# A change to a kernel

A Trainium2 kernel in raw Bass. Each change is traced through the code before it is run; then its result is given, and at the end why.

## The inputs

The reference program's inputs, by name, type and shape:

~~~text
x: float32 [625, 512]
src: int32 [10625]
dst: int32 [10625]
edge_type_3: int32 [10625]
node_type_3: int32 [625]
L0_gnn_W_rel: float32 [3, 512, 512]
L0_gnn_b_rel: float32 [3, 512]
L0_gnn_W_self: float32 [3, 512, 512]
L0_gnn_b_self: float32 [3, 512]
L0_mix_Wqkv: float32 [1536, 512]
L0_mix_temperature: float32 [8, 1, 1]
L0_mix_Wproj: float32 [512, 512]
L0_mix_bproj: float32 [512]
L0_ffn_switch_w: float32 [16, 512]
L0_ffn_switch_b: float32 [16]
L0_ffn_expert_w: float32 [16, 512, 512]
L0_ffn_expert_b: float32 [16, 512]
~~~

## The kernel

This version passes the check below. Parts that the changes do not touch are left out, as marked.

~~~python
import concourse.bass as bass
from concourse import mybir
from contextlib import ExitStack
def gps_layer_kernel(
    nc: bass.Bass,
    x: bass.AP,
    src: bass.AP,
    dst: bass.AP,
    edge_type: bass.AP,
    node_type: bass.AP,
    W_rel: bass.AP,
    b_rel: bass.AP,
    W_self: bass.AP,
    b_self: bass.AP,
    Wqkv: bass.AP,
    temperature: bass.AP,
    Wproj: bass.AP,
    bproj: bass.AP,
    switch_w: bass.AP,
    switch_b: bass.AP,
    expert_w: bass.AP,
    expert_b: bass.AP,
    out: bass.AP,
):
    F32, F16, I32, U32 = mybir.dt.float32, mybir.dt.float16, mybir.dt.int32, mybir.dt.uint32
    ALU = mybir.AluOpType
    ACT = mybir.ActivationFunctionType
    AX = mybir.AxisListType
    P = 128
    N, D = x.shape
    NE = src.shape[0]
    R = W_rel.shape[0]
    NTY = W_self.shape[0]
    H = temperature.shape[0]
    DH = D // H
    EX = switch_w.shape[0]
    CAP = int(1.2 * N / EX)
    NT = (N + P - 1) // P
    TAIL = N - (NT - 1) * P
    NP = NT * P
    KC = D // P
    HP = D // P
    EPS = 1e-5
    WS = 256.0
    RS = 1.0 / WS
    WIN = 32
    NW = NP // WIN
    WT = NW // NT
    J = 5
    GE = J * P
    NG = -(-NE // GE)
    NG += NG % 2
    EPAD = NG * GE
    EC = 85
    EP = NE // EC
    assert EP * EC == NE and EP <= P and NE + GE <= EPAD
    NOKEY = 5000.0
    CS = 48
    HALF = 64
    NBT = EX // 2
    EH = EX // 2
    assert CAP <= CS and EH * CS <= D
    OOB = 100000
    ctx = ExitStack()
    with ctx:
        def sb(name, shape, dt):
            return ctx.enter_context(nc.sbuf_tensor(name, shape, dt))
        def sem(name):
            return ctx.enter_context(nc.semaphore(name))
        NSTAGE, NSPLIT = 3, 4
        x_sb = sb("x_sb", [P, NT, D], F32)
# ... lines 72 to 81 left out
        qnT = early[:, 7680:10240].rearrange("p (g n) -> p g n", g=HP)
# ... lines 83 to 88 left out
        NY = 4
# ... lines 90 to 92 left out
        Pm = xs[:, 0:HP, :]
# ... lines 94 to 98 left out
            .rearrange("p (k e c) -> p k e c", k=KC, e=EX)
        attnT = sb("attnT", [P, HP, P], F32)
        ksumB = xs[:, NT - 1, :]
        k_sum = xs[:, NT - 2, :]
        pre = at_sb[:].rearrange("p t n -> p (t n)").bitcast(F32)
        edges = pre[:, 0:4 * EC].bitcast(I32).rearrange("p (a c) -> p a c", a=4)
        ef = pre[:, 4 * EC:8 * EC].rearrange("p (a c) -> p a c", a=4)
        cmp = pre[:, 8 * EC:10 * EC].rearrange("p (a c) -> p a c", a=2)
        padk = pre[0:1, 10 * EC:10 * EC + EPAD - NE]
        ident = sb("ident", [P, P], F32)
        onesf = sb("onesf", [P, P], F32)
        ones16 = sb("ones16", [P, P], F16)
        tri16 = sb("tri16", [P, P], F16)
        iota_s = sb("iota_s", [P, EX * CS], F16)
        iota_d = sb("iota_d", [P, R, NP], F16)
        iota_e = sb("iota_e", [P, EX], F32)
        sel_rel = sb("sel_rel", [P, R, P], F16)
        sel_row = sb("sel_row", [P, NTY + 1, P], F16)
        brow = sb("brow", [P, D], F32)
        brow_hi = sb("brow_hi", [P, D], F16)
        brow_lo = sb("brow_lo", [P, D], F16)
        temp = sb("temp", [P, HP], F32)
        swb = sb("swb", [P, EX], F32)
        sw_sb = sb("sw_sb", [EX, D], F32)
        swT = sb("swT", [P, KC, EX], F32)
        cnt = sb("cnt", [P, NW], F32)
        lim = sb("lim", [1, NW + 4], F32)
        num = sb("num", [1, NW], F32)
        limi = sb("limi", [1, NW + 1], I32)
        wkeys = sb("wkeys", [P, NW, 2, J], F32)
        gkeys = sb("gkeys", [P, 2, NG, J], F32)
# ... lines 130 to 142 left out
        tbank = [ctx.enter_context(nc.psum_tensor(f"tbank{i}", [P, KC, P], F32)) for i in range(3)]
        mbank = [ctx.enter_context(nc.psum_tensor(f"mbank{i}", [P, D], F32)) for i in range(3)]
        abank = [ctx.enter_context(nc.psum_tensor(f"abank{i}", [P, D], F32)) for i in range(2)]
        key_dram = nc.dram_tensor("key_scratch", (2, EPAD), F32, kind="Internal").ap()
        owner_dram = nc.dram_tensor("owner_scratch", (NBT * P, 2), F32, kind="Internal").ap()
        EXPERTS = [f"e{e}" for e in range(EX)]
        MATS = ["k", "v", "q", "r0", "p", "r1", "r2", "s0", "s1", "s2"] + EXPERTS
        def turns(m):
            return [("turn", m, kc) for kc in range(KC)]
        def directs(m):
            return [("direct", m, h) for h in range(2)]
        def tiles(kind, *rest):
            return [(kind, *rest, t) for t in range(NT)]
        def weave(main, between):
            done, mixed = 0, []
            for i, task in enumerate(main):
                upto = min(len(between), -(-len(between) * (i + 1) // (len(main) - 1)))
                mixed += [task] + between[done:upto]
                done = upto
            return mixed
        def expert(e):
            return [("ex", e, kc) for kc in range(KC)]
        AHEAD = 9
        V = turns("v")
        TASKS = [("norm", 0)] + turns("k") + [("norm", 1), ("norm", 2), ("x", 0), ("norm", 3), ("norm", 4), ("x", 1)]
# ... lines 168 to 181 left out
        AGGPARTS = 5
        BATCHES = [(0, 2), (2, NT)]
# ... lines 184 to 203 left out
        def dispatch(half):
            return [("dp", half, part, kc) for kc in range(KC) for part in range(2)]
# ... lines 206 to 214 left out
            def __init__(self, banks, name):
                self.banks, self.readers, self.first = banks, [], {}
                self.filled, self.act, self.dve = sem(name + "_filled"), sem(name + "_act"), sem(name + "_dve")
            def add(self, task, readers):
                self.first[task] = len(self.readers)
                self.readers.append(readers)
            def bank(self, task):
                return self.banks[self.first[task] % len(self.banks)]
            def count(self, u, reader):
                return sum(reader in r for r in self.readers[:u + 1])
            def wait_filled(self, eng, task):
                eng.wait_ge(self.filled, self.first[task] + 1)
            def wait_act(self, eng, task):
                eng.wait_ge(self.act, self.count(self.first[task], "A"))
            def wait_free(self, eng, task):
                u = self.first[task] - len(self.banks)
                if u >= 0:
                    self.wait_use(eng, u)
            def wait_emptied(self, eng, task):
                self.wait_use(eng, self.first[task])
            def wait_use(self, eng, u):
                if "D" in self.readers[u]:
                    eng.wait_ge(self.dve, self.count(u, "D"))
                else:
                    eng.wait_ge(self.act, self.count(u, "A"))
        tr, mr = Ring(tbank, "turn"), Ring(mbank, "prod")
        MM_READERS = {"k": "A", "q": "A", "v": "D", "r": "AD", "s": "D"}
        for task in TASKS:
# ... lines 243 to 265 left out
        DIRECT = [task for task in TASKS if task[0] == "direct"]
        place = [(whi[i][:], wlo[i][:]) for i in range(NSPLIT)]
        def kdn(ap):
            return ap.rearrange("p (k n) -> p k n", k=KC)
# ... lines 270 to 277 left out
        PLACE = {"k": 0, "v": 1, "q": 2, "r0": 3, "r1": 0, "r2": 1, "s0": 2, "s1": 3, "s2": 0,
# ... lines 279 to 281 left out
        FREED = {4: ("y", NT - 1), 5: ("y", NT - 1), 6: ("self", NT - 1, NTY - 1), 7: ("agg", NT - 1),
                 8: ("agg", NT - 1)}
        def last_use(m):
            if m[0] == "e":
                return ("ex", int(m[1:]))
            return ("self", NT - 1, int(m[1])) if m[0] == "s" else ("mm", m, NT - 1)
        BEFORE = {}
# ... lines 289 to 295 left out
        s_par = sem("params_in")
        s_const = sem("constants")
# ... lines 298 to 302 left out
        s_lnd = sem("even_tile_normalised")
        s_lna = sem("odd_tile_normalised")
# ... lines 305 to 308 left out
        s_blo = sem("bias_lo")
# ... lines 310 to 317 left out
        s_ohf = sem("onehots_free")
# ... lines 319 to 331 left out
        s_init = sem("owners_cleared")
        s_scat = sem("owners_scattered")
        s_own = sem("owners_in")
        s_bt = sem("token_bias_in")
        s_base = sem("base_ready")
        s_add = [sem(f"results_added{i}") for i in range(NY)]
        s_scaled = sem("results_scaled")
        s_out = sem("stored")
        s_pool = sem("pool_step")
        block = ctx.enter_context(nc.Block())
        def rows(t):
            return TAIL if t == NT - 1 else P
        def stage_of(m):
            return stage[MATS.index(m) % NSTAGE]
        def wait_stage(eng, m):
            i = MATS.index(m)
            eng.wait_ge(s_w[i % NSTAGE], 16 * (i // NSTAGE + (i % NSTAGE > 0)))
        def hi_of(m):
            return place[PLACE[m]][0]
        def lo_of(m):
            return place[PLACE[m]][1]
        def wait_split(eng, m):
            if ("turn", m, KC - 1) in tr.first:
                tr.wait_emptied(eng, ("turn", m, KC - 1))
            else:
                eng.wait_ge(s_dlo, DIRECT.index(("direct", m, 1)) + 1)
        def wait_place(eng, m):
            if BEFORE[m] is not None:
                mr.wait_filled(eng, BEFORE[m])
        def slots_in(task):
            return tr.bank(task)[:].rearrange("p k n -> p (k n)")[:, 0:EH * CS]
        def dispatched(task):
            _, half, part, kc = task
            return bT[:, kc, half * EH:(half + 1) * EH, part * HALF:part * HALF + CS]
        @block.sync
        def _(sp):
            for t in range(NT):
                if t == NT - 1:
                    sp.wait_ge(s_const, 2)
                sp.dma_start(x_sb[0:rows(t), t, :], x[t * P:t * P + rows(t), :]).then_inc(s_x[t], 16)
            source = {"k": Wqkv[D:2 * D], "v": Wqkv[2 * D:3 * D], "q": Wqkv[0:D], "p": Wproj}
            for r in range(R):
# ... lines 374 to 378 left out
            for i, m in enumerate(MATS):
# ... lines 380 to 385 left out
                if m == f"e{EX - 2}":
                    for t in range(NT):
                        sp.wait_ge(s_base, t + 1)
                        sp.dma_start(out[t * P:t * P + rows(t), :], x_sb[0:rows(t), t, :]).then_inc(s_out, 16)
                if i == 0:
                    for kc in range(KC):
# ... lines 392 to 400 left out
        def _(pool):
            steps = [0]
            def link(ins):
                steps[0] += 1
                ins.then_inc(s_pool, 1)
                pool.wait_ge(s_pool, steps[0])
            link(nc.gpsimd.memset(ident[:], 0.0))
            nc.gpsimd.affine_select(out=ident[:], in_=ident[:], compare_op=ALU.not_equal, fill=1.0, base=0,
                                    pattern=[[-1, P]], channel_multiplier=1).then_inc(s_const, 1)
            nc.gpsimd.memset(x_sb[:, NT - 1, :], 0.0).then_inc(s_const, 1)
            link(nc.gpsimd.memset(edges[:, 2, :], 2 ** 20))
            flat = "(p c) -> p c"
            pool.dma_start(edges[0:EP, 1, :], dst.rearrange(flat, c=EC)).then_inc(s_edge, 16)
            pool.dma_start(edges[0:EP - 1, 2, :], dst[1:1 + (EP - 1) * EC].rearrange(flat, c=EC)).then_inc(s_edge, 16)
            pool.dma_start(edges[EP - 1:EP, 2, 0:EC - 1], dst[1 + (EP - 1) * EC:NE].unsqueeze(0)).then_inc(s_edge, 16)
            pool.dma_start(edges[0:EP, 0, :], src.rearrange(flat, c=EC)).then_inc(s_edge, 16)
            pool.dma_start(edges[0:EP, 3, :], edge_type.rearrange(flat, c=EC)).then_inc(s_edge, 16)
            link(nc.gpsimd.memset(brow[:], 0.0))
            link(nc.gpsimd.memset(nt_i[:], 0))
            pool.dma_start(brow[0:R, :], b_rel).then_inc(s_par, 16)
            pool.dma_start(brow[R:R + NTY, :], b_self).then_inc(s_par, 16)
            pool.dma_start(brow[R + NTY:R + NTY + 1, :], bproj.unsqueeze(0)).then_inc(s_par, 16)
            pool.dma_start(nt_i[:, 0:NT - 1], node_type[0:(NT - 1) * P].rearrange("(t p) -> p t", p=P),
                           allow_slow_non_contiguous=True).then_inc(s_par, 16)
            pool.dma_start(nt_i[0:TAIL, NT - 1:NT], node_type[(NT - 1) * P:N].unsqueeze(1)).then_inc(s_par, 16)
            tv = temperature.rearrange("(g h) a b -> h (a b g)", h=2)
            for h in range(2):
                pool.dma_start(temp[h * DH:(h + 1) * DH, :], tv[h:h + 1, :].to_broadcast([DH, HP]),
                               allow_slow_non_contiguous=True).then_inc(s_par, 16)
            pool.dma_start(swb[:], switch_b.unsqueeze(0).to_broadcast([P, EX])).then_inc(s_par, 16)
            pool.dma_start(sw_sb[:], switch_w).then_inc(s_par, 16)
            link(nc.gpsimd.memset(sel_rel[:], 0.0))
            link(nc.gpsimd.memset(sel_row[:], 0.0))
            nc.gpsimd.affine_select(out=sel_rel[:], in_=sel_rel[:], compare_op=ALU.not_equal, fill=WS,
                                    base=-(N - (NT - 1) * P), pattern=[[-1000, R], [1, P]], channel_multiplier=1000)
            nc.gpsimd.affine_select(out=sel_row[:, 0:NTY, :], in_=sel_row[:, 0:NTY, :], compare_op=ALU.not_equal,
                                    fill=WS, base=-R, pattern=[[-1, NTY], [0, P]], channel_multiplier=1)
            nc.gpsimd.affine_select(out=sel_row[:, NTY, :], in_=sel_row[:, NTY, :], compare_op=ALU.not_equal,
                                    fill=RS, base=-R - NTY, pattern=[[0, P]], channel_multiplier=1)
            nc.gpsimd.memset(attnT[:], 0.0)
            nc.gpsimd.memset(onesf[:], 1.0).then_inc(s_const, 1)
            nc.gpsimd.iota(iota_s[:], [[1, EX * CS]], base=0, channel_multiplier=0, allow_small_or_imprecise_dtypes=True)
            nc.gpsimd.iota(iota_d[:], [[NP, R], [1, NP]], base=0, channel_multiplier=0,
                           allow_small_or_imprecise_dtypes=True).then_inc(s_const, 1)
            tr.wait_filled(pool, ("x", NT - 1))
            for t in range(1, NT):
                mr.wait_emptied(pool, ("mm", "k", t))
                link(nc.gpsimd.tensor_tensor(k_sum, k_sb[:, 0, :] if t == 1 else k_sum, k_sb[:, t, :], ALU.add))
            pool.sem_inc(s_ksum, 1)
            nc.gpsimd.iota(iota_e[:], [[1, EX]], base=-EX, channel_multiplier=0,
                           allow_small_or_imprecise_dtypes=True)
            link(nc.gpsimd.memset(ones16[:], 1.0))
            nc.gpsimd.affine_select(out=tri16[:], in_=ones16[:], compare_op=ALU.is_gt, fill=0.0, base=0,
                                    pattern=[[1, P]], channel_multiplier=-1).then_inc(s_const, 1)
            link(nc.gpsimd.memset(padk, NOKEY))
            pool.wait_ge(s_ekey, 1)
            pool.dma_start(key_dram[0, 0:NE].rearrange(flat, c=EC), ef[0:EP, 0, :]).then_inc(s_kst, 16)
            pool.dma_start(key_dram[1, 0:NE].rearrange(flat, c=EC), ef[0:EP, 3, :]).then_inc(s_kst, 16)
            for k in range(2):
                pool.dma_start(key_dram[k:k + 1, NE:EPAD], padk).then_inc(s_kst, 16)
            pool.wait_ge(s_kst, 64)
            for k in range(2):
# ... lines 463 to 465 left out
            with pool.Fori(0, NW) as w:
                start = pool.value_load(limi[0:1, bass.ds(w, 1)], min_val=0, max_val=NE)
                pool.dma_start(wkeys[:, bass.ds(w, 1), :, :].rearrange("p w k j -> p (w k) j"),
                               key_dram[:, bass.ds(start, GE)].rearrange("k (p j) -> p k j", j=J))\
                    .then_inc(s_wk, 16)
            nc.gpsimd.memset(nobody[:], OOB).then_inc(s_const, 1)
            nc.gpsimd.iota(token[:, :, 0].bitcast(I32), [[P, NT]], base=0, channel_multiplier=1)\
                .then_inc(s_const, 1)
            pool.wait_ge(s_const, 7)
            pool.dma_start(owner_dram.rearrange("(i p) c -> p i c", p=P), nobody[:].bitcast(F32))\
                .then_inc(s_init, 16)
            pool.wait_ge(s_init, 16)
            pool.wait_ge(s_slot, len(BATCHES))
            for t in range(NT):
                n = rows(t)
                pool.indirect_dma_start(bias_tok[0:n, t, :], None, expert_b,
                                        bass.IndirectOffsetOnAxis(ap=slots[0:n, 1, t:t + 1].bitcast(U32), axis=0),
                                        bounds_check=EX - 1, oob_is_err=False).then_inc(s_bt, 16)
            for t in range(NT):
                n = rows(t)
# ... lines 486 to 491 left out
            for i in range(NBT):
# ... lines 493 to 495 left out
                pool.indirect_dma_start(out, bass.IndirectOffsetOnAxis(
                    ap=owner[0:HALF + CS, i, 0:1].bitcast(U32), axis=0), yexp[0:HALF + CS, i % NY, :], None, bounds_check=N - 1,
                    oob_is_err=False, compute_op=ALU.add).then_inc(s_add[i % NY], 16)
        @block.tensor
        def _(pe):
            def turn(task, chunks):
                tr.wait_free(pe, task)
                for i, chunk in enumerate(chunks):
                    last = nc.tensor.transpose(tr.bank(task)[:, i, :], chunk, ident[:])
                last.then_inc(tr.filled, 1)
            def row_chunks(rows_of):
                return [rows_of[:, kc * P:(kc + 1) * P] for kc in range(KC)]
            def split_product(bank, m, cols, bias):
                first = True
                for kc in range(KC):
                    a, b = xhi[:, kc, cols], xlo[:, kc, cols]
                    for lhs, rhs in ((a, hi_of(m)), (a, lo_of(m)), (b, hi_of(m))):
                        last = nc.tensor.matmul(bank, lhs, rhs[:, kc, :], start=first, stop=False,
                                                skip_group_check=True)
                        first = False
                if bias is not None:
                    for part in (brow_hi, brow_lo):
                        last = nc.tensor.matmul(bank, bias, part[:], start=False, stop=False, skip_group_check=True)
                return last
            def window(bank, b, first):
                for st in range(NT):
                    for j in range(J):
                        last = nc.tensor.matmul(bank[:, st * R * WIN:(st + 1) * R * WIN],
                                                onehot_s[:, b, j, st * P:(st + 1) * P],
                                                onehot_d[:, b, j, :, :].rearrange("p r d -> p (r d)"),
                                                start=(first and st == 0 and j == 0), stop=False,
                                                skip_group_check=True)
                return last
            def self_product(t, r):
                u = mr.first[("self", 0, r)]
                pe.wait_ge(mr.dve, t * NTY + mr.count(u - 3, "D"))
                split_product(mr.bank(("self", 0, r))[:], f"s{r}", bass.ds(t * P, P), sel_row[:, r, :])\
                    .then_inc(mr.filled, 1)
            pe.wait_ge(s_const, 1)
            for task in TASKS:
                kind, i = task[0], task[-1]
                if kind == "turn":
                    m = task[1]
                    if m == MATS[0]:
                        pe.wait_ge(s_first[i], 16)
                    else:
                        wait_stage(pe, m)
                    turn(task, row_chunks(stage_of(m)[:, i, :]))
                elif kind == "x":
                    pe.wait_ge(s_lna if i % 2 else s_lnd, i // 2 + 1)
                    turn(task, row_chunks(xs[:, i, :]))
                elif kind == "mm":
# ... lines 548 to 550 left out
                    if m == "r0" and i == 0:
                        pe.wait_ge(s_blo, 1)
                        pe.wait_ge(s_const, 3)
                    if i == 0:
                        wait_split(pe, m)
                    if m[0] == "r" and i == NT - 1:
                        bias = sel_rel[:, int(m[1]), :]
                    mr.wait_free(pe, task)
                    split_product(mr.bank(task)[:], m, slice(i * P, (i + 1) * P), bias).then_inc(mr.filled, 1)
                elif kind == "kv":
                    mr.wait_free(pe, task)
                    mr.wait_emptied(pe, ("mm", "k", NT - 1))
                    mr.wait_emptied(pe, ("mm", "v", NT - 1))
                    for g in range(HP):
                        c = slice(g * P, (g + 1) * P)
                        for t in range(NT):
                            last = nc.tensor.matmul(mr.bank(task)[:, c], v_sb[:, t, c], k_sb[:, t, c],
                                                    start=(t == 0), stop=(t == NT - 1))
                    last.then_inc(mr.filled, 1)
                elif kind == "ks":
                    pe.wait_ge(s_const, 3)
                    mr.wait_free(pe, task)
                    pe.wait_ge(s_ksum, 1)
# ... lines 574 to 582 left out
                elif kind == "p":
# ... lines 584 to 586 left out
                    mr.wait_free(pe, task)
                    nc.tensor.matmul(mr.bank(task)[:], attnT[:, i, :], projT[:, i, :], start=True,
                                     stop=True).then_inc(mr.filled, 1)
                elif kind == "y":
                    if i == 0:
                        mr.wait_emptied(pe, ("p", HP - 1))
                        tr.wait_emptied(pe, ("qt", NT - 1))
                    mr.wait_free(pe, task)
                    for g in range(HP):
                        nc.tensor.matmul(mr.bank(task)[:], qnT[:, g, i * P:(i + 1) * P], Pm[:, g, :],
                                         start=(g == 0), stop=False, skip_group_check=True)
                    for part in (brow_hi, brow_lo):
                        last = nc.tensor.matmul(mr.bank(task)[:], sel_row[:, NTY, :], part[:],
                                                start=False, stop=False, skip_group_check=True)
                    last.then_inc(mr.filled, 1)
                elif kind == "ab":
                    for r in range(NTY):
                        wait_split(pe, f"s{r}")
                    pe.wait_ge(s_lim, 1)
                    ordered = pe.value_load(limi[0:1, NW:NW + 1], min_val=0, max_val=1)
                    with pe.If(ordered > 0):
                        with pe.Fori(0, NT) as t:
                            for i in range(WT):
                                if i < NTY:
                                    self_product(t, i)
                                pe.wait_ge(s_abf, t * WT + i + 1)
                                pe.wait_ge(s_oh, t * WT + i + 1)
                                window(abank[i % 2], i % 2, True).then_inc(s_ohf, 1)
                    with pe.Else():
                        with pe.Fori(0, NW // 2) as pair:
                            for b in range(2):
                                pe.wait_ge(s_abf, pair * 2 + b + 1)
                                for o in range(2):
                                    pe.wait_ge(s_oh, (pair * 2 + b) * NG + o + 1)
                                    window(abank[b], o, o == 0).then_inc(s_ohf, 1)
                                with pe.Fori(1, NG // 2) as gp:
                                    for o in range(2):
                                        pe.wait_ge(s_oh, (pair * 2 + b) * NG + gp * 2 + o + 1)
                                        window(abank[b], o, False).then_inc(s_ohf, 1)
                        with pe.Fori(0, NT) as t:
                            for r in range(NTY):
                                self_product(t, r)
                elif kind == "sw":
                    tr.wait_free(pe, task)
                    for kc in range(KC):
                        last = nc.tensor.transpose(tr.bank(task)[:, 0, kc * EX:(kc + 1) * EX],
                                                   sw_sb[:, kc * P:(kc + 1) * P], ident[0:EX, 0:EX])
                    last.then_inc(tr.filled, 1)
                elif kind == "agg":
                    u, t, count = task[0:2], task[1], R * NT // AGGPARTS
# ... lines 637 to 646 left out
                    if i == AGGPARTS - 1:
                        last.then_inc(mr.filled, 1)
                elif kind == "lx":
                    pe.wait_ge(s_ln, i + 1)
                    turn(task, row_chunks(xs[:, i, :]))
                elif kind == "lo":
                    tr.wait_emptied(pe, ("lx", i))
                    for kc in range(KC):
                        last = nc.tensor.matmul(abank[0][:, i * EX:(i + 1) * EX], xfT[:, i % 2, kc, :],
                                                swT[:, kc, :], start=(kc == 0), stop=(kc == KC - 1))
                    last.then_inc(s_lgp, 1)
                elif kind == "pos":
                    pe.wait_ge(s_const, 5)
                    pe.wait_ge(s_oh16, i + 1)
                    for t in range(*BATCHES[i]):
                        for o in range(t + 1):
                            last = nc.tensor.matmul(abank[1][:, t * EX:(t + 1) * EX],
                                                    tri16[:] if o == t else ones16[:], oh16[:, o, :],
                                                    start=(o == 0), stop=(o == t))
                    last.then_inc(s_cum, 1)
                elif kind == "dp":
                    _, half, part, kc = task
                    pe.wait_ge(s_xlo if part else s_xhi, NT)
                    pe.wait_ge(s_sel, NT)
                    tr.wait_free(pe, task)
                    for t in range(NT):
                        n = rows(t)
                        last = nc.tensor.matmul(slots_in(task), xf[0:n, part, t, kc * P:(kc + 1) * P],
                                                slot_of[0:n, t, half * EH * CS:(half + 1) * EH * CS],
                                                start=(t == 0), stop=(t == NT - 1))
                    last.then_inc(tr.filled, 1)
                elif kind == "ex":
                    e, u = task[1], ("ex", task[1])
# ... lines 680 to 688 left out
                    if i == KC - 1:
                        last.then_inc(mr.filled, 1)
        @block.scalar
        def _(act):
            act.wait_ge(s_mv, 1)
            nc.scalar.activation(sd[:, 1, :], sd[:, 0, :], ACT.Sqrt).then_inc(s_sd, 1)
            for task in TASKS:
                kind, i = task[0], task[-1]
                if kind in ("turn", "x", "qt", "sw", "lx"):
# ... lines 698 to 718 left out
                    if kind == "lx":
                        act.wait_ge(s_ln, i + 1)
                        nc.scalar.activation(xf[:, 0, i, :], xs[:, i, :], ACT.Copy, scale=WS).then_inc(s_xhi, 1)
                elif kind == "dp" and task[1:3] != (0, 1):
                    if task[1:] == (0, 0, 0):
# ... lines 724 to 731 left out
                        wait_stage(act, m)
                    c = slice(i * KC // 2, (i + 1) * KC // 2)
                    nc.scalar.activation(hi_of(m)[:, c, :], stage_of(m)[:, c, :], ACT.Copy, scale=WS)\
                        .then_inc(s_dhi, 1)
                elif kind == "norm" and i % 2 == 1:
                    act.wait_ge(s_norm, 1)
                    nc.scalar.activation(xs[:, i, :], x_sb[:, i, :], ACT.Identity, bias=sd[:, 2, i:i + 1],
                                         scale=sd[:, 3, i:i + 1]).then_inc(s_lna, 1)
                elif kind == "bias":
                    act.wait_ge(s_par, 9 * 16)
                    nc.scalar.activation(brow_hi[:], brow[:], ACT.Copy, scale=WS).then_inc(s_bhi, 1)
                elif kind == "mm" and task[1][0] in "kqr":
                    m = task[1]
                    mr.wait_filled(act, task)
                    if m[0] == "r":
                        nc.scalar.activation(xr[:, 0, int(m[1]) * NT + i, :], mr.bank(task)[:], ACT.Copy,
                                             scale=RS).then_inc(mr.act, 1)
                    else:
                        nc.scalar.activation((k_sb if m == "k" else q_sb)[:, i, :], mr.bank(task)[:], ACT.Relu,
                                             scale=RS * RS).then_inc(mr.act, 1)
                elif kind == "ks":
                    mr.wait_filled(act, task)
                    nc.scalar.activation(ksumB, mr.bank(task)[:], ACT.Copy).then_inc(mr.act, 1)
                elif kind == "p":
                    mr.wait_filled(act, task)
                    nc.scalar.activation(Pm[:, i, :], mr.bank(task)[:], ACT.Copy).then_inc(mr.act, 1)
                elif kind == "ab":
                    act.sem_inc(s_abf, 2)
                    act.wait_ge(s_kst, 64)
                    counts = at_sb[:].rearrange("p (r s) n -> p s r n", s=NT)
                    def empty_window(w, b):
                        v = abank[b][:, 0:NT * R * WIN].rearrange("p (s r d) -> p s r d", s=NT, r=R)
                        nc.scalar.activation(counts[:, :, :, bass.ds(w * WIN, WIN)], v, ACT.Copy)\
                            .then_inc(s_abf, 1)
                    act.wait_ge(s_lim, 1)
                    ordered = act.value_load(limi[0:1, NW:NW + 1], min_val=0, max_val=1)
                    with act.If(ordered > 0):
                        with act.Fori(0, NT) as t:
                            for i in range(WT):
                                act.wait_ge(s_ohf, t * WT + i + 1 + 2)
                                empty_window(t * WT + i, i % 2)
                    with act.Else():
                        with act.Fori(0, NW // 2) as pair:
                            for b in range(2):
                                act.wait_ge(s_ohf, (pair * 2 + b + 1) * NG + 2)
                                empty_window(pair * 2 + b, b)
                elif kind == "dev":
# ... lines 779 to 784 left out
                elif kind == "ex" and i == KC - 1:
# ... lines 786 to 789 left out
                    nc.scalar.activation(ylow[0:CS, e % 2, :], mr.bank(u)[HALF:HALF + CS, :], ACT.Copy,
                                         scale=RS * RS).then_inc(mr.act, 1)
        @block.vector
        def _(dve):
            steps = [0]
            def link(ins):
                steps[0] += 1
                ins.then_inc(s_step, 1)
                dve.wait_ge(s_step, steps[0])
            V = nc.vector
            def deviation(c, n):
                link(V.reciprocal(sd[:, 2, c:c + n], sd[:, 1, c:c + n]))
                link(V.tensor_tensor(sd[:, 2, c:c + n], sd[:, 2, c:c + n], sd[:, 0, c:c + n], ALU.mult))
                link(V.tensor_tensor(sd[:, 2, c:c + n], sd[:, 2, c:c + n], sd[:, 1, c:c + n], ALU.add))
                link(V.reciprocal(sd[:, 3, c:c + n], sd[:, 2, c:c + n]))
            def turned_low(task, low, high, scale):
                tr.wait_act(dve, task)
                V.scalar_tensor_tensor(out=low, in0=tr.bank(task)[:], scalar=scale, in1=high, op0=ALU.mult,
                                       op1=ALU.subtract).then_inc(tr.dve, 1)
            def kcn(ap):
                return ap.rearrange("p (k n) -> p k n", k=KC)
# ... lines 811 to 837 left out
            def edge_limits():
                link(V.memset(lim[:], 0.0))
                dve.wait_ge(s_cntp, 1)
                link(V.tensor_copy(lim[:, 1:NW], abank[0][0:1, 0:NW - 1]))
                link(V.memset(lim[:, NW:NW + 1], float(NE)))
                link(V.tensor_tensor(num[:], lim[:, 1:NW + 1], lim[:, 0:NW], ALU.subtract))
                link(V.tensor_reduce(lim[:, NW + 1:NW + 2], num[:], AX.X, ALU.max))
                link(V.tensor_scalar(lim[:, NW + 2:NW + 3], lim[:, NW + 1:NW + 2], float(GE), None, ALU.is_le))
                link(V.tensor_scalar(lim[:, NW + 3:NW + 4], abank[0][0:1, NW - 1:NW], 0.0, None, ALU.is_equal))
                link(V.tensor_tensor(lim[:, NW:NW + 1], lim[:, NW + 2:NW + 3], lim[:, NW + 3:NW + 4], ALU.mult))
                V.tensor_copy(limi[:], lim[:, 0:NW + 1]).then_inc(s_lim, 1)
            def onehots(b, w, keys_s, keys_d):
                V.tensor_tensor(onehot_d[:, b], iota_d[:, :, bass.ds(w * WIN, WIN)].unsqueeze(1)
                                .to_broadcast([P, J, R, WIN]),
                                keys_d.unsqueeze(3).to_broadcast([P, J, R, WIN]), ALU.is_equal)
                for j in range(J):
                    last = V.tensor_scalar(onehot_s[:, b, j, 0:N], iota_s[:, 0:N], keys_s[:, :, j], None,
                                           ALU.is_equal)
                last.then_inc(s_oh, 1)
            def self_term(t, r):
                u = mr.first[("self", 0, r)]
                bank, mask = mr.bank(("self", 0, r))[:], nmask[:, r, bass.ds(t, 1)]
                mine = xs[:, bass.ds(t, 1), :].rearrange("p t d -> p (t d)")
                dve.wait_ge(mr.filled, t * NTY + u + 1)
                if r == 0:
                    V.tensor_scalar(mine, bank, mask, None, ALU.mult).then_inc(mr.dve, 1)
                else:
                    dve.wait_ge(mr.dve, t * NTY + mr.count(u, "D") - 1)
                    V.scalar_tensor_tensor(out=mine, in0=bank, scalar=mask, in1=mine, op0=ALU.mult,
                                           op1=ALU.add).then_inc(mr.dve, 1)
            for task in TASKS:
# ... lines 869 to 880 left out
                    c = slice(i * P, (i + 1) * P)
                    turned_low(task, xlo[:, :, c], xhi[:, :, c], 1.0)
                elif kind == "norm" and i % 2 == 0:
                    V.tensor_scalar(xs[:, i, :], x_sb[:, i, :], mv[:, i, 0:1], sd[:, 3, i:i + 1], ALU.subtract,
                                    ALU.mult).then_inc(s_lnd, 1)
                elif kind == "bias":
                    dve.wait_ge(s_bhi, 1)
                    V.scalar_tensor_tensor(out=brow_lo[:], in0=brow[:], scalar=WS, in1=brow_hi[:], op0=ALU.mult,
                                           op1=ALU.subtract).then_inc(s_blo, 1)
                    link(V.tensor_copy(rt[:, 0, :], nt_i[:]))
                    for r in range(NTY):
                        V.tensor_scalar(nmask[:, r, :], rt[:, 0, :], float(r), RS * RS, ALU.is_equal, ALU.mult)\
                            .then_inc(s_step, 1)
                        steps[0] += 1
                    dve.wait_ge(s_step, steps[0])
                elif kind == "edge":
                    edge_keys()
                elif kind == "lim":
                    edge_limits()
                elif kind == "mm" and task[1] == "v":
                    mr.wait_filled(dve, task)
                    V.tensor_scalar(v_sb[:, i, :], mr.bank(task)[:], RS * RS, None, ALU.mult).then_inc(mr.dve, 1)
                elif kind == "mm" and task[1][0] == "r":
                    n = int(task[1][1]) * NT + i
                    mr.wait_act(dve, task)
                    V.scalar_tensor_tensor(out=xr[:, 1, n, :], in0=mr.bank(task)[:], scalar=RS,
                                           in1=xr[:, 0, n, :], op0=ALU.mult, op1=ALU.subtract)\
                        .then_inc(mr.dve, 1)
                elif kind == "kv":
                    dve.wait_ge(s_const, 3)
                    dve.wait_ge(s_par, 9 * 16)
                    mr.wait_filled(dve, task)
                    for h in range(2):
                        c = slice(h * DH, (h + 1) * DH)
                        last = V.tensor_tensor(attnT[c, :, c], kcn(mr.bank(task)[:])[c, :, c],
                                               temp[c, :].unsqueeze(2).to_broadcast([DH, HP, DH]), ALU.mult)
                    last.then_inc(mr.dve, 1)
                elif kind == "den":
                    if i == 0:
                        mr.wait_act(dve, ("ks",))
                        mr.wait_act(dve, ("mm", "q", NT - 1))
                    link(V.tensor_tensor(prod[:, i % 2, :], q_sb[:, i, :], ksumB, ALU.mult))
                    link(V.tensor_reduce(den[:, 0, i, :], prod[:, i % 2, :].rearrange("p (h d) -> p h d", h=H),
                                         AX.X, ALU.add))
                    link(V.tensor_scalar(den[:, 0, i, :], den[:, 0, i, :], 100.0, None, ALU.max))
                    link(V.reciprocal(den[:, 1, i, :], den[:, 0, i, :]))
                    qv = q_sb[:, i, :].rearrange("p (h d) -> p h d", h=H)
                    V.tensor_tensor(qv, qv, den[:, 1, i, :].unsqueeze(2).to_broadcast([P, H, DH]), ALU.mult)\
                        .then_inc(s_qn, 1)
                elif kind == "y":
                    mr.wait_filled(dve, task)
                    V.tensor_tensor(x_sb[:, i, :], mr.bank(task)[:], x_sb[:, i, :], ALU.add).then_inc(mr.dve, 1)
                elif kind == "ab":
                    link(V.memset(onehot_s[:, :, :, N:N + 1], 1.0))
                    V.memset(onehot_s[:, :, :, N + 1:NP], 0.0).then_inc(s_ohf, 2)
                    dve.wait_ge(s_const, 4)
                    dve.wait_ge(s_wk, 16 * NW)
                    dve.wait_ge(s_gk, 32)
                    ordered = dve.value_load(limi[0:1, NW:NW + 1], min_val=0, max_val=1)
                    with dve.If(ordered > 0):
                        with dve.Fori(0, NT) as t:
                            for i in range(WT):
                                dve.wait_ge(s_ohf, t * WT + i + 1)
                                kw = wkeys[:, bass.ds(t * WT + i, 1), :, :]
                                onehots(i % 2, t * WT + i, kw[:, :, 0, :],
# ... lines 946 to 948 left out
                    with dve.Else():
                        with dve.Fori(0, NW) as w:
                            with dve.Fori(0, NG // 2) as gp:
                                for o in range(2):
                                    dve.wait_ge(s_ohf, w * NG + gp * 2 + o + 1)
                                    kg = gkeys[:, :, bass.ds(gp * 2 + o, 1), :]
                                    onehots(o, w, kg[:, 0], kg[:, 1].rearrange("p w j -> p j w"))
# ... lines 956 to 958 left out
                elif kind == "agg" and i == AGGPARTS - 1:
                    u, t = task[0:2], task[1]
                    if t == 0:
                        mr.wait_emptied(dve, ("self", NT - 1, NTY - 1))
                    mr.wait_filled(dve, u)
                    V.scalar_tensor_tensor(out=xs[:, t, :], in0=mr.bank(u)[:], scalar=RS, in1=xs[:, t, :],
# ... lines 965 to 969 left out
                    link(V.bn_aggr(mv[:, t, :], stats[:, t, :]))
                    V.tensor_scalar(sd[:, 0, t:t + 1], mv[:, t, 1:2], EPS, None, ALU.add).then_inc(s_mv, 1)
                elif kind == "dev":
                    dve.wait_ge(s_sd, i + 2)
# ... lines 974 to 1057 left out
_INS = ['x', 'src', 'dst', 'edge_type_3', 'node_type_3', 'L0_gnn_W_rel', 'L0_gnn_b_rel', 'L0_gnn_W_self',
        'L0_gnn_b_self', 'L0_mix_Wqkv', 'L0_mix_temperature', 'L0_mix_Wproj', 'L0_mix_bproj', 'L0_ffn_switch_w',
        'L0_ffn_switch_b', 'L0_ffn_expert_w', 'L0_ffn_expert_b']
def kernel(**inputs):
# ... lines 1062 to 1067 left out
    for name in _INS:
        a = _np.ascontiguousarray(inputs[name])
        arrays[f"in_{name}_dram"] = a
        args.append(nc.dram_tensor(f"in_{name}_dram", a.shape, _mybir.dt.from_np(a.dtype), kind="ExternalInput").ap())
    shape = inputs['x'].shape
    args.append(nc.dram_tensor("out_0_dram", shape, _mybir.dt.float32, kind="ExternalOutput").ap())
# ... lines 1074 to 1077 left out
~~~

## The check

Each version is built for the chip and then run in the instruction-level simulator with its race detector on. The run must end, and the outputs must be finite and agree with the reference within bounds. A version can fail by a data race, a semaphore race, a deadlock, NaN or inf, wrong values, a read of memory that it has not written, or a refusal by the build. The simulator fills memory that was never written with NaN and refuses most reads of bytes that still belong to an earlier tile.

## Change 1, to the kernel above

~~~diff
--- before.py
+++ after.py
@@ -105,6 +105,10 @@
         ef = pre[:, 4 * EC:8 * EC].rearrange("p (a c) -> p a c", a=4)
         cmp = pre[:, 8 * EC:10 * EC].rearrange("p (a c) -> p a c", a=2)
         padk = pre[0:1, 10 * EC:10 * EC + EPAD - NE]
+        o = 10 * EC + EPAD - NE
+        types_i = pre[0:NTY, o:o + NP].bitcast(I32)
+        types_f = pre[0:NTY, o + NP:o + 2 * NP]
+        bproj_all = pre[:, o + 2 * NP:o + 2 * NP + D]
         ident = sb("ident", [P, P], F32)
         onesf = sb("onesf", [P, P], F32)
         ones16 = sb("ones16", [P, P], F16)
@@ -113,10 +117,13 @@
         iota_d = sb("iota_d", [P, R, NP], F16)
         iota_e = sb("iota_e", [P, EX], F32)
         sel_rel = sb("sel_rel", [P, R, P], F16)
-        sel_row = sb("sel_row", [P, NTY + 1, P], F16)
+        sel_type = sb("sel_type", [NTY, P], F16)
         brow = sb("brow", [P, D], F32)
         brow_hi = sb("brow_hi", [P, D], F16)
         brow_lo = sb("brow_lo", [P, D], F16)
+        type_of = brow[0:NTY, 0:NP // 2].bitcast(F16)
+        SELF_ROW = P - 8
+        row_index = sb("row_index", [P, 1], F32)
         temp = sb("temp", [P, HP], F32)
         swb = sb("swb", [P, EX], F32)
         sw_sb = sb("sw_sb", [EX, D], F32)
@@ -338,6 +345,9 @@
         s_scaled = sem("results_scaled")
         s_out = sem("stored")
         s_pool = sem("pool_step")
+        s_bproj = sem("bproj_added")
+        s_types = sem("type_rows_ready")
+        PARAMS = 10
         block = ctx.enter_context(nc.Block())
         def rows(t):
             return TAIL if t == NT - 1 else P
@@ -417,9 +427,11 @@
             pool.dma_start(edges[0:EP, 3, :], edge_type.rearrange(flat, c=EC)).then_inc(s_edge, 16)
             link(nc.gpsimd.memset(brow[:], 0.0))
             link(nc.gpsimd.memset(nt_i[:], 0))
+            link(nc.gpsimd.memset(types_i, -1))
             pool.dma_start(brow[0:R, :], b_rel).then_inc(s_par, 16)
-            pool.dma_start(brow[R:R + NTY, :], b_self).then_inc(s_par, 16)
-            pool.dma_start(brow[R + NTY:R + NTY + 1, :], bproj.unsqueeze(0)).then_inc(s_par, 16)
+            pool.dma_start(brow[SELF_ROW:SELF_ROW + NTY, :], b_self).then_inc(s_par, 16)
+            pool.dma_start(bproj_all, bproj.unsqueeze(0).to_broadcast([P, D])).then_inc(s_par, 16)
+            pool.dma_start(types_i[:, 0:N], node_type.unsqueeze(0).to_broadcast([NTY, N])).then_inc(s_par, 16)
             pool.dma_start(nt_i[:, 0:NT - 1], node_type[0:(NT - 1) * P].rearrange("(t p) -> p t", p=P),
                            allow_slow_non_contiguous=True).then_inc(s_par, 16)
             pool.dma_start(nt_i[0:TAIL, NT - 1:NT], node_type[(NT - 1) * P:N].unsqueeze(1)).then_inc(s_par, 16)
@@ -429,14 +441,18 @@
                                allow_slow_non_contiguous=True).then_inc(s_par, 16)
             pool.dma_start(swb[:], switch_b.unsqueeze(0).to_broadcast([P, EX])).then_inc(s_par, 16)
             pool.dma_start(sw_sb[:], switch_w).then_inc(s_par, 16)
+            assert NP - N > NTY and SELF_ROW > TAIL + R
             link(nc.gpsimd.memset(sel_rel[:], 0.0))
-            link(nc.gpsimd.memset(sel_row[:], 0.0))
-            nc.gpsimd.affine_select(out=sel_rel[:], in_=sel_rel[:], compare_op=ALU.not_equal, fill=WS,
-                                    base=-(N - (NT - 1) * P), pattern=[[-1000, R], [1, P]], channel_multiplier=1000)
-            nc.gpsimd.affine_select(out=sel_row[:, 0:NTY, :], in_=sel_row[:, 0:NTY, :], compare_op=ALU.not_equal,
-                                    fill=WS, base=-R, pattern=[[-1, NTY], [0, P]], channel_multiplier=1)
-            nc.gpsimd.affine_select(out=sel_row[:, NTY, :], in_=sel_row[:, NTY, :], compare_op=ALU.not_equal,
-                                    fill=RS, base=-R - NTY, pattern=[[0, P]], channel_multiplier=1)
+            link(nc.gpsimd.memset(sel_type[:], 0.0))
+            link(nc.gpsimd.affine_select(out=sel_rel[:], in_=sel_rel[:], compare_op=ALU.not_equal, fill=WS,
+                                         base=-TAIL, pattern=[[-1000, R], [1, P]], channel_multiplier=1000))
+            link(nc.gpsimd.affine_select(out=sel_rel[:, 0, :], in_=sel_rel[:, 0, :], compare_op=ALU.not_equal,
+                                         fill=WS, base=SELF_ROW - TAIL - 1, pattern=[[1, P]],
+                                         channel_multiplier=-1))
+            nc.gpsimd.affine_select(out=sel_type[:], in_=sel_type[:], compare_op=ALU.not_equal, fill=1.0,
+                                    base=-TAIL - 1, pattern=[[1, P]], channel_multiplier=-1)
+            nc.gpsimd.iota(row_index[:], [[0, 1]], base=0, channel_multiplier=1,
+                           allow_small_or_imprecise_dtypes=True)
             nc.gpsimd.memset(attnT[:], 0.0)
             nc.gpsimd.memset(onesf[:], 1.0).then_inc(s_const, 1)
             nc.gpsimd.iota(iota_s[:], [[1, EX * CS]], base=0, channel_multiplier=0, allow_small_or_imprecise_dtypes=True)
@@ -447,6 +463,11 @@
                 mr.wait_emptied(pool, ("mm", "k", t))
                 link(nc.gpsimd.tensor_tensor(k_sum, k_sb[:, 0, :] if t == 1 else k_sum, k_sb[:, t, :], ALU.add))
             pool.sem_inc(s_ksum, 1)
+            pool.wait_ge(s_lnd, (NT + 1) // 2)
+            pool.wait_ge(s_lna, NT // 2)
+            pool.wait_ge(s_par, PARAMS * 16)
+            for t in range(NT):
+                nc.gpsimd.tensor_tensor(x_sb[:, t, :], x_sb[:, t, :], bproj_all, ALU.add).then_inc(s_bproj, 1)
             nc.gpsimd.iota(iota_e[:], [[1, EX]], base=-EX, channel_multiplier=0,
                            allow_small_or_imprecise_dtypes=True)
             link(nc.gpsimd.memset(ones16[:], 1.0))
@@ -517,19 +538,23 @@
                     for part in (brow_hi, brow_lo):
                         last = nc.tensor.matmul(bank, bias, part[:], start=False, stop=False, skip_group_check=True)
                 return last
-            def window(bank, b, first):
+            def window(bank, b, w, first):
+                if first:
+                    at = (NT - 1) * R * WIN
+                    nc.tensor.matmul(bank[:, at:at + WIN], sel_type[:], type_of[:, bass.ds(w * WIN, WIN)],
+                                     start=True, stop=False, skip_group_check=True)
                 for st in range(NT):
                     for j in range(J):
                         last = nc.tensor.matmul(bank[:, st * R * WIN:(st + 1) * R * WIN],
                                                 onehot_s[:, b, j, st * P:(st + 1) * P],
                                                 onehot_d[:, b, j, :, :].rearrange("p r d -> p (r d)"),
-                                                start=(first and st == 0 and j == 0), stop=False,
+                                                start=False, stop=False,
                                                 skip_group_check=True)
                 return last
             def self_product(t, r):
                 u = mr.first[("self", 0, r)]
                 pe.wait_ge(mr.dve, t * NTY + mr.count(u - 3, "D"))
-                split_product(mr.bank(("self", 0, r))[:], f"s{r}", bass.ds(t * P, P), sel_row[:, r, :])\
+                split_product(mr.bank(("self", 0, r))[:], f"s{r}", bass.ds(t * P, P), None)\
                     .then_inc(mr.filled, 1)
             pe.wait_ge(s_const, 1)
             for task in TASKS:
@@ -593,15 +618,13 @@
                         tr.wait_emptied(pe, ("qt", NT - 1))
                     mr.wait_free(pe, task)
                     for g in range(HP):
-                        nc.tensor.matmul(mr.bank(task)[:], qnT[:, g, i * P:(i + 1) * P], Pm[:, g, :],
-                                         start=(g == 0), stop=False, skip_group_check=True)
-                    for part in (brow_hi, brow_lo):
-                        last = nc.tensor.matmul(mr.bank(task)[:], sel_row[:, NTY, :], part[:],
-                                                start=False, stop=False, skip_group_check=True)
+                        last = nc.tensor.matmul(mr.bank(task)[:], qnT[:, g, i * P:(i + 1) * P], Pm[:, g, :],
+                                                start=(g == 0), stop=(g == HP - 1))
                     last.then_inc(mr.filled, 1)
                 elif kind == "ab":
                     for r in range(NTY):
                         wait_split(pe, f"s{r}")
+                    pe.wait_ge(s_types, 1)
                     pe.wait_ge(s_lim, 1)
                     ordered = pe.value_load(limi[0:1, NW:NW + 1], min_val=0, max_val=1)
                     with pe.If(ordered > 0):
@@ -611,18 +634,18 @@
                                     self_product(t, i)
                                 pe.wait_ge(s_abf, t * WT + i + 1)
                                 pe.wait_ge(s_oh, t * WT + i + 1)
-                                window(abank[i % 2], i % 2, True).then_inc(s_ohf, 1)
+                                window(abank[i % 2], i % 2, t * WT + i, True).then_inc(s_ohf, 1)
                     with pe.Else():
                         with pe.Fori(0, NW // 2) as pair:
                             for b in range(2):
                                 pe.wait_ge(s_abf, pair * 2 + b + 1)
                                 for o in range(2):
                                     pe.wait_ge(s_oh, (pair * 2 + b) * NG + o + 1)
-                                    window(abank[b], o, o == 0).then_inc(s_ohf, 1)
+                                    window(abank[b], o, pair * 2 + b, o == 0).then_inc(s_ohf, 1)
                                 with pe.Fori(1, NG // 2) as gp:
                                     for o in range(2):
                                         pe.wait_ge(s_oh, (pair * 2 + b) * NG + gp * 2 + o + 1)
-                                        window(abank[b], o, False).then_inc(s_ohf, 1)
+                                        window(abank[b], o, pair * 2 + b, False).then_inc(s_ohf, 1)
                         with pe.Fori(0, NT) as t:
                             for r in range(NTY):
                                 self_product(t, r)
@@ -738,7 +761,7 @@
                     nc.scalar.activation(xs[:, i, :], x_sb[:, i, :], ACT.Identity, bias=sd[:, 2, i:i + 1],
                                          scale=sd[:, 3, i:i + 1]).then_inc(s_lna, 1)
                 elif kind == "bias":
-                    act.wait_ge(s_par, 9 * 16)
+                    act.wait_ge(s_par, PARAMS * 16)
                     nc.scalar.activation(brow_hi[:], brow[:], ACT.Copy, scale=WS).then_inc(s_bhi, 1)
                 elif kind == "mm" and task[1][0] in "kqr":
                     m = task[1]
@@ -887,6 +910,10 @@
                     dve.wait_ge(s_bhi, 1)
                     V.scalar_tensor_tensor(out=brow_lo[:], in0=brow[:], scalar=WS, in1=brow_hi[:], op0=ALU.mult,
                                            op1=ALU.subtract).then_inc(s_blo, 1)
+                    link(V.tensor_copy(types_f, types_i))
+                    dve.wait_ge(s_blo, 1)
+                    dve.wait_ge(s_const, 3)
+                    V.tensor_scalar(type_of, types_f, row_index[0:NTY, :], None, ALU.is_equal).then_inc(s_types, 1)
                     link(V.tensor_copy(rt[:, 0, :], nt_i[:]))
                     for r in range(NTY):
                         V.tensor_scalar(nmask[:, r, :], rt[:, 0, :], float(r), RS * RS, ALU.is_equal, ALU.mult)\
@@ -908,7 +935,7 @@
                         .then_inc(mr.dve, 1)
                 elif kind == "kv":
                     dve.wait_ge(s_const, 3)
-                    dve.wait_ge(s_par, 9 * 16)
+                    dve.wait_ge(s_par, PARAMS * 16)
                     mr.wait_filled(dve, task)
                     for h in range(2):
                         c = slice(h * DH, (h + 1) * DH)
@@ -928,6 +955,7 @@
                     V.tensor_tensor(qv, qv, den[:, 1, i, :].unsqueeze(2).to_broadcast([P, H, DH]), ALU.mult)\
                         .then_inc(s_qn, 1)
                 elif kind == "y":
+                    dve.wait_ge(s_bproj, i + 1)
                     mr.wait_filled(dve, task)
                     V.tensor_tensor(x_sb[:, i, :], mr.bank(task)[:], x_sb[:, i, :], ALU.add).then_inc(mr.dve, 1)
                 elif kind == "ab":
~~~

### Trace

1. The hunks, in order:
 - New views in `pre` (the bytes of `at_sb`): `types_i`, `types_f`, `bproj_all`, placed after `padk`.
 - `sel_row` is replaced by `sel_type` [NTY,128] F16. `type_of` overlays `brow[0:NTY]`, and `row_index` [128,1] is new.
 - Semaphores `s_bproj` and `s_types`; `PARAMS = 10`.
 - Pool: memset of `types_i`; `b_self` to brow rows 120 up; `bproj` and `node_type` broadcast; selectors and `row_index` rebuilt.
 - Pool: adds `bproj_all` into `x_sb` after normalisation.
 - PE: `window` starts with a type matmul; `self_product` has no bias; `y` has no bias; PE waits on `s_types`.
 - ACT and DVE: waits at `PARAMS * 16`; DVE builds `type_of` and waits on `s_bproj`.

2. Sizes. The tasks name norms 0 to 4 and x_sb has NT tiles, so NT=5, NP=640 and NW=20. The mats r0..r2 and s0..s2 give R=3 and NTY=3. KC=4 gives D=512. `counts` views at_sb as [R*NT, NP], so a partition holds 15*640 F16 = 19200 bytes = 4800 F32. EPAD-NE is under 2*640 plus the rounding to an even NG. NG rounds up to even and EPAD >= NE+640, so the pad is between 640 and 1279. Then o <= 850+1279 = 2129, and the end is at most 2129+1280+512 = 3921 < 4800. The views fit and are disjoint from edges, ef, cmp and padk. SBUF use shrinks: 1024 bytes of sel_row become 256+4.

3. Does `s_par` still count correctly? The DMAs are b_rel, b_self, bproj_all, types_i, two for nt_i, two for temp, swb and sw_sb: ten, so 160. The printed waits (bias, kv and the new pool wait) all use 160. No partial count is relied on.

4. Selectors. `sel_rel` first select: fills where 1000(p-r)+c = TAIL, hence p=r, c=TAIL, as before. Second, on r=0: 120-TAIL-1+c-p = 0 gives p=120, c=TAIL+1; p=122, c=TAIL+3. It also fills lower p down to 119-TAIL at c=0. Would that row be a b_rel row? The assert `SELF_ROW > TAIL + R` makes 119-TAIL >= 3, so every such brow row is the memset zero. Rows 123..127 are zero too. `NP - N > NTY` keeps c at most 127. `sel_type` fills 1.0 at c=TAIL+1+p for p=0..2, the same positions.
 Both sel_rel selects now follow `link`, so each in-place read meets finished bytes.

5. Scale. brow_hi+brow_lo = WS*b, times sel WS, gives WS*WS*b; xr is RS times that, WS*b_self in row TAIL+1+k of relation 0, last tile. Aggregation multiplies by counts and then RS. The old self bias was WS*WS*b times nmask RS*RS, also b. A node of type k gets one such unit, and types of -1 beyond N match no row. The values agree, provided the agg contraction covers all rows of the tile; its lines are left out.

6. The window in PSUM. `at` = 4*3*32 = 384, columns 384..415 of a 512-column bank. Operands: sel_type K=3, M=128; type_of K=3, 32 columns; both F16, from partition 0. As the Trainium skill says in its PSUM page, `first_mm` clears bits of the whole bank on the quadrants written; M=128 covers all four. The next matmuls with start=False find clear bits at columns 0..383 and 416..479 and overwrite, then accumulate for j=1..4. Columns 384..415 have their bit set and add the edge counts to the type counts.
 Could the types be added twice? In the ordered branch each w = t*4+i calls once with True: t=0,i=0 is w=0; t=2,i=1 is w=9; t=4,i=3 is w=19, slice 608..639. In the other branch only o==0 of the first pair has True; the gp loop passes False. One addition per window. Each first call stands after `pe.wait_ge(s_abf, ...)`, so the bank is empty by then.

7. `type_of` overlays brow bytes 0..1279 of rows 0..2. Brow's printed readers are brow_hi on ACT and brow_lo on DVE. DVE waits `s_bhi` >= 1, then `s_blo` >= 1, before the write. The DMAs into brow are covered by ACT's wait for 160, reached through s_bhi. types_i landed by the same chain, and the pool memset of it is linked before the DMA. types_f is linked. row_index is written on pool before the onesf memset carrying the third `s_const`; pool cores each run their instructions in order, so completion of the later one covers it, and DVE waits for 3. Could that wait block for ever? Pool reaches onesf with only its own links before it: no. PE waits `s_types` before any window and had `s_const` 3 at r0, which covers sel_type.

8. Pool adds bproj into x_sb. Normalisation reads tiles 0,2,4 (s_lnd to 3) and 1,3 (s_lna to 2); pool waits exactly these. Statistics reads on DVE precede them in the chain to s_norm. The bproj_all load is covered by 160. DVE `y` waits `s_bproj` >= i+1, and pool increments in tile order: i=0 at 1, i=4 at 5. Does pool stall a producer it depends on? Norms precede the k products it already waited for, and nothing it waits on needs s_ekey or s_kst. No cycle. Both operands are SBUF F32, which pool may read.
 Padding rows of x_sb get bproj, as the old bias over all 128 columns gave them.

9. ACT later overwrites at_sb in `empty_window`. Are pool's reads of bproj_all finished? ACT waits `s_kst` >= 64, whose DMAs are issued after the linked ones16 and padk memsets, later on pool than the adds. DVE reads of types_f finish before s_types, then PE, then s_ohf, then ACT. Ordered.

10. Removed pieces. `y` now closes its group at g=3, HP=4, with start at g=0 over one full bank. The earlier r0 wait on s_blo still guards brow_hi and brow_lo for the relation bias. self_product reads only weights, and x copies. No printed use of `sel_row` remains. edge_keys and kernel are partly left out; the printed views give them no part of the new region.

11. Weighing: no fault follows from the printed lines. The riskiest access is `type_of` over the brow bytes, closed by `dve.wait_ge(s_blo, 1)` after the s_bhi wait; next is bproj_all under at_sb, closed by `act.wait_ge(s_kst, 64)`. The residual risk is in the unprinted agg rows. The forecast is a pass.

Verdict before the run: it passes the check (chance of passing: 83 in 100).

### Result

The version passed the check.

## Why change 1 passed

A near version failed with a data race:

~~~text
RaceCondition: Single-core race (core 0)
READ(row_index) without proper synchronization with prior op WRITE(row_index) which is Pool instruction #33, but this READ is only synchronized with Pool instructions through #17.
Prior Instruction I-171 :  PL Iota out=[dt.float32@row_index_set:[[1, 128], [1, 1]]] pattern=[[0, 1]] base=0 channel_multiplier=1 
[cut]
~~~

From that version to this one:

~~~diff
--- before.py
+++ after.py
@@ -913,4 +913,5 @@
                     link(V.tensor_copy(types_f, types_i))
                     dve.wait_ge(s_blo, 1)
+                    dve.wait_ge(s_const, 3)
                     V.tensor_scalar(type_of, types_f, row_index[0:NTY, :], None, ALU.is_equal).then_inc(s_types, 1)
                     link(V.tensor_copy(rt[:, 0, :], nt_i[:]))
~~~

The easiest place to break is the new pointer scalar `row_index[0:NTY, :]`, which DVE reads to build `type_of`. Pool writes it with `nc.gpsimd.iota(row_index[:], ...)`, an instruction with no increment of its own.

The other DVE waits nearby do not reach it. `s_blo` leads back through `s_bhi` to ACT's `s_par` wait. That wait covers DMAs which Pool issued before the iota.

The near version stopped there. Its message names the iota as Pool instruction #33 and says the read was synchronized only through #17. The one differing line is `dve.wait_ge(s_const, 3)`. The first two increments come from the `ident` select and the `x_sb` memset. The third is on `nc.gpsimd.memset(onesf[:], 1.0)`, which follows the iota. Both outputs span 128 partitions from 0, so each Q7 core does its share of the iota before its share of the memset.

The deciding rule comes from the message: a cross-engine read needs a wait that reaches the write. That the later Pool increment suffices follows from the Trainium skill's account of cores and completion in the GPSIMD reference. A chip run of either version: not run.

The `type_of` overlay on `brow` is held by `dve.wait_ge(s_blo, 1)`, and `bproj_all` under `at_sb` by `act.wait_ge(s_kst, 64)`.

The trace in hindsight. The forecast was right. Step 7 decided it: it placed the `row_index` iota before the memset that carries the third `s_const` increment and named DVE's wait for 3. That is the very line whose absence raced. Its final ranking put `type_of` over `brow` and then `bproj_all` ahead of `row_index`, so the riskiest access was not the one the near run exposed.

The recounts hold: ten DMAs give 160, the views end by 3921 of 4800 F32, and the type columns are 384..415.

Step 5 rested on the left-out agg lines, step 8 on the left-out statistics lines and step 10 on unseen parts of `edge_keys` and `kernel`. The pass settles those doubts for the simulator's check only.

To carry over. When a change adds a small constant written by Pool without an increment and read by another engine, count the shared semaphore to the first increment after that write that sits on a Pool compute instruction. Then check that the reader waits for that count or has another wait that reaches the write, since a wait on DMAs Pool issued earlier does not cover it.
